# A change to a kernel

A Trainium2 kernel in raw Bass. Each change is traced through the code before it is run; then its result is given, and at the end why.

## The inputs

The reference program's inputs, by name, type and shape:

~~~text
x: float32 [1250, 1024]
src: int32 [20000]
dst: int32 [20000]
edge_type_8: int32 [20000]
L0_gnn_weight: float32 [8, 1024, 1024]
L0_gnn_root: float32 [1024, 1024]
L0_gnn_bias: float32 [1024]
L0_gnn_w_gate: float32 [2048, 1024]
L0_gnn_b_gate: float32 [1024]
L1_gnn_W: float32 [1024, 1024]
L1_gnn_b: float32 [1024]
~~~

## The kernel

This version passes the check below. Parts that the changes do not touch are left out, as marked.

~~~python
import concourse.bass as bass
from concourse import mybir
from contextlib import ExitStack
F32 = mybir.dt.float32
F32R = mybir.dt.float32r
F16 = mybir.dt.float16
BF16 = mybir.dt.bfloat16
I32 = mybir.dt.int32
I16 = mybir.dt.int16
ALU = mybir.AluOpType
ACT = mybir.ActivationFunctionType
AXIS_X = mybir.AxisListType.X
P = 128
N, D, R, E = 1250, 1024, 8, 20000
NT = (N + P - 1) // P
NPAD = NT * P
LAST = N - (NT - 1) * P
KT = D // P
HW = 512
EPART, ECOL = 125, E // 125
PAIR = 2 * P
NPAIR = (E + NT * (PAIR - 1)) // PAIR
ETILES = 2 * NPAIR
NKEY = NT * R
# ... lines 25 to 27 left out
UNITS_Y = 2 * R
TILES_BODY = 2 * NT
SUBSTEPS = 2 * TILES_BODY
YROWS = R * NPAD
NCOL = NPAD // 2
# ... lines 33 to 45 left out
def one_each(eng, at, step, last=None):
    body, s0 = at
    with eng.Fori(body, body + 2) as i:
        for n in range(SUBSTEPS):
            step(i, s0 + n, [((i - body) * SUBSTEPS + n, n)])
        if last is not None:
            last((i - body) * SUBSTEPS + (SUBSTEPS - 1), SUBSTEPS - 1)
# ... lines 53 to 55 left out
    if last is not None:
        last(NPAIR - 1, rest - 1)
def dense(eng, body, step, last=None):
    with eng.Fori(body, body + 2) as i:
        for s in range(SUBSTEPS):
            step(i, s, [((i - body) * DENSE + n, n) for n in DENSE_PAIRS[s]])
        if last is not None:
            last((i - body) * DENSE + (DENSE - 1), DENSE - 1)
# ... lines 64 to 70 left out
class Chain:
    def __init__(self, eng, sem):
        self.eng, self.sem, self.at, self.steps = eng, sem, 0, 0
    def link(self, ins):
        ins.then_inc(self.sem, 1)
        self.at = self.at + 1
        self.steps += 1
        self.eng.wait_ge(self.sem, self.at)
    def enter(self, turn, per_turn):
        self.before, self.steps = self.at, 0
        self.at = turn * per_turn + self.before
    def leave(self, turns, per_turn):
        assert self.steps == per_turn, (self.steps, per_turn)
        self.at = self.before + turns * per_turn
def gnn_resnorm_kernel(nc, x, src, dst, edge_type, w_rel, w_root, b_root, w_gate, b_gate, w_gcn, b_gcn, out):
    def dram(name, shape, dt=F32):
        return nc.dram_tensor(name, shape, dt, kind="Internal").ap()
    y_d = dram("y", ((UNITS_Y + 4) * NPAD, HW))
    agg_d = dram("agg", (NPAD, HW))
    x1_d = dram("x1", (NPAD, D))
    count_d = dram("edge_count", (P, NT * NPAD), I16)
    hhi_d = dram("h_hi", (KT * P, D))
    hlo_d = dram("h_lo", (KT * P, D))
    rec_d = dram("records", (P * ETILES, 4), I32)
    inv_d = dram("inverse_count", (P * NKEY, 1))
    ctx = ExitStack()
    with ctx:
# ... lines 98 to 100 left out
        for name, size in (("xt_hi", KT * NPAD * 4), ("xt_lo", KT * NPAD * 4), ("w_hi", 32 * KB), ("w_lo", 32 * KB),
                           ("work", 28 * KB), ("split_hi", 8 * KB), ("split_lo", 8 * KB), ("raw_w", 4 * KB),
# ... lines 103 to 105 left out
        def place(name, shape, dt, where, skip=0):
            return nc.alloc_sbuf_tensor_at(name, shape, dt, offset=at[where] + skip)
# ... lines 108 to 113 left out
            base += (size + 31) // 32 * 32
            return t
        XHI = place("XHI", [P, KT * NPAD], F32R, "xt_hi")
        XLO = place("XLO", [P, KT * NPAD], F32R, "xt_lo")
        WHI = place("WHI", [P, 2 * KT * HW], F32R, "w_hi")
        WLO = place("WLO", [P, 2 * KT * HW], F32R, "w_lo")
        WORK = place("WORK", [P, 7 * D], F32, "work")
        SPHI = place("SPHI", [P, 2 * D], F32R, "split_hi")
        SPLO = place("SPLO", [P, 2 * D], F32R, "split_lo")
        STAGE = place("STAGE", [P, 2, HW], F32, "stage")
        ONEHOT = place("ONEHOT", [P, 2, 2, P], F32R, "onehot")
        xhi = XHI[:, :].rearrange("p (k n) -> p k n", k=KT)
        xlo = XLO[:, :].rearrange("p (k n) -> p k n", k=KT)
        GCN = 2 * KT * HW
        gcn_hi = XHI[:, 0:GCN].rearrange("p (k n) -> p k n", k=KT)
# ... lines 129 to 135 stand in the diff
        gcn_raw = place("GCNRAW", [P, GCN], F32, "xt_lo")[:, :].rearrange("p (k n) -> p k n", k=KT)
        whi = WHI[:, :].rearrange("p (b k n) -> p b k n", b=2, k=KT)
        wlo = WLO[:, :].rearrange("p (b k n) -> p b k n", b=2, k=KT)
        hhi = WHI[:, :].rearrange("p (s n) -> p s n", s=KT)
        hlo = WLO[:, :].rearrange("p (s n) -> p s n", s=KT)
        sp_hi = SPHI[:, :].rearrange("p (r e n) -> p r e n", r=2, e=2)
        sp_lo = SPLO[:, :].rearrange("p (r e n) -> p r e n", r=2, e=2)
        HST_HI = place("HST_HI", [P, D], F32R, "stage")
        HST_LO = place("HST_LO", [P, D], F32R, "xt_hi", (UT + D) * 4)
        CIN = [place("CIN0", [P, NPAD], I16, "stage"), place("CIN1", [P, NPAD], I16, "raw_w")]
        U = WORK[:, 0:NT * HW].rearrange("p (g n) -> p g n", g=NT)
        COUNT = WORK[:, 0:NT * NPAD // 2].bitcast(I16).rearrange("p (g n) -> p g n", g=NT)
        RAW2 = place("RAW2", [P, 2, HW], F32, "raw_w")
        RAW3 = place("RAW3", [P, 2, HW], F32, "early")
# ... lines 150 to 156 stand in the diff
        GATE = place("GATE", [P, D], F32, "split_hi", 4 * D)[:, :]
        X1 = place("X1", [P, D], F32, "split_lo", 4 * D)[:, :]
        HLAST = place("HLAST", [P, 2, D], F32R, "work")
        res = [WORK[:, (2 + b) * D:(3 + b) * D] for b in range(2)]
        result = [WORK[:, (5 + b) * D:(6 + b) * D] for b in range(2)]
        CHUNK = 16
        KEYHOT = place("KEYHOT", [P, 2, CHUNK, NKEY], F16, "split_hi")
        LOCHOT = place("LOCHOT", [P, 2, CHUNK, P], F16, "split_lo")
        DSTHOT = place("DSTHOT", [P, 4, NCOL], BF16, "split_hi")
        SRCHOT = place("SRCHOT", [P, 4, P], BF16, "split_hi", 4 * NCOL * 2)
        TALLY = place("TALLY", [P, 2, NCOL], I32, "split_lo")
        WORTH = place("WORTH", [P, ETILES], F32, "raw_w")
        PADREC = place("PADREC", [P, ETILES, 4], I32, "split_hi")
        MEMB = WORK[0:EPART, 0:NT * ECOL].rearrange("p (g c) -> p g c", g=NT)
        SCAN = [WORK[0:EPART, (1 + b) * NT * ECOL:(2 + b) * NT * ECOL].rearrange("p (g c) -> p g c", g=NT) for b in range(2)]
        def temp(n, dt=F32):
            return WORK[0:EPART, NT * ECOL + n * ECOL:NT * ECOL + (n + 1) * ECOL].bitcast(dt)
        T_SRC, T_DST, T_TYPE, T_LOC, T_GRP, T_GRPF = temp(0, I32), temp(1, I32), temp(2, I32), temp(3, I32), temp(4, I32), temp(5)
# ... lines 175 to 177 left out
        EARLIER = WORK[0:EPART, 3 * NT * ECOL:3 * NT * ECOL + EPART]
        ONES = WORK[0:EPART, 3 * NT * ECOL + P:3 * NT * ECOL + 2 * P]
        KEY = place("KEY", [EPART, ECOL], F32, "onehot")
        REC = place("REC", [P, ETILES, 4], I32, "records")
        W_EDGE = place("W_EDGE", [P, ETILES], F32, "records", 16 * ETILES)
        RREC = place("RREC", [P, 2, RING, 4], I32, "records", 20 * ETILES)
        IOTA = small("IOTA", [P, P], F16)
        IDENT = small("IDENT", [P, P], F32)
# ... lines 186 to 188 left out
        DINV = small("DINV", [P, NT], F32)
        SRC_LOC = place("SRC_LOC", [P, ETILES], F32, "early")
        CELL = place("CELL", [P, ETILES], F32, "early", 4 * ETILES)
        ADDR = place("ADDR", [EPART, ECOL], I32, "early", 8 * ETILES)
        COLS = place("COLS", [P, NCOL], F16, "early", 8 * ETILES + 4 * ECOL)
        INV = place("INV", [P, NKEY], F32, "early", 8 * ETILES + 4 * ECOL + 2 * NCOL)
# ... lines 195 to 197 left out
        STATS = small("STATS", [P, 2, 6], F32)
# ... lines 199 to 204 left out
        PG = ctx.enter_context(nc.psum_tensor("PG", [P, 4, HW], F32))
        PM = ctx.enter_context(nc.psum_tensor("PM", [P, 4, HW], F32))
        def sem(name):
            return ctx.enter_context(nc.semaphore(name))
# ... lines 209 to 215 left out
        w_split = sem("w_split")
# ... lines 217 to 234 left out
        w_ready = sem("w_ready")
        deg_ready = sem("deg_ready")
        dinv_ready = sem("dinv_ready")
        hot_ready = sem("hot_ready")
        cells_done = sem("cells_done")
        cells_taken = sem("cells_taken")
        cells_added = sem("cells_added")
        count_out = sem("count_out")
        work_clear = sem("work_clear")
        got = [sem(f"got{b}") for b in range(ROWS)]
        msg_hi = sem("msg_hi")
        msg_split = sem("msg_split")
        pair_ready = sem("pair_ready")
        pair_done = sem("pair_done")
        pair_added = sem("pair_added")
# ... lines 250 to 255 stand in the diff
        gate_ready = sem("gate_ready")
        u_ready = sem("u_ready")
        u_turned = sem("u_turned")
        u_hi = sem("u_hi")
        u_split = sem("u_split")
        tanh_done = sem("tanh_done")
        z_done = sem("z_done")
        z_read = sem("z_read")
        x1_ready = sem("x1_ready")
        x1_turned = sem("x1_turned")
        x1_hi = sem("x1_hi")
        x1_split = sem("x1_split")
        x1_out = sem("x1_out")
        var_ready = sem("var_ready")
        rstd_ready = sem("rstd_ready")
        h_done = sem("h_done")
        h_hi = sem("h_hi")
        h_split = sem("h_split")
# ... lines 274 to 279 stand in the diff
        res_in = [sem(f"res_in{b}") for b in range(2)]
        bias1_in = sem("bias1_in")
        out_ready = sem("out_ready")
        out_done = [sem(f"out_done{b}") for b in range(2)]
        passed_pool = sem("passed_pool")
        passed_dve = sem("passed_dve")
        dve_chain = sem("dve_chain")
        pool_chain = sem("pool_chain")
        block = ctx.enter_context(nc.Block())
        def after(eng, s, value):
            if not (isinstance(value, int) and value <= 0):
                eng.wait_ge(s, value)
        @block.sync
        def _(sp):
            def load_w(raw, b, weight, h):
                for c in range(2):
                    rows = weight[c * (D // 2):(c + 1) * (D // 2), h * HW:(h + 1) * HW]
                    sp.dma_start(raw[:, c * (KT // 2):(c + 1) * (KT // 2), :],
                                 rows.rearrange("(k p) n -> p k n", p=P)).then_inc(w_in[b], 16)
            def load_unit(n, b, weight, h):
                sp.wait_ge(gemm_done, (n - 1) * NT)
                load_w(wraw[:, b, :, :], b, weight, h)
            def load_x(t):
                if t >= 2:
                    sp.wait_ge(x_turned, 2 * (t - 1))
                rows = min(P, N - t * P)
                sp.dma_start(XIN[0:rows, t % 2, :], x[t * P:t * P + rows, :]).then_inc(x_in[t % 2], 16)
            def first_unit(k):
                sp.dma_start(wraw[:, 0, k, :], w_rel[0][k * P:(k + 1) * P, 0:HW]).then_inc(w0_in[k], 16)
# ... lines 309 to 314 left out
            for temp_i, a in ((T_SRC, src), (T_DST, dst), (T_TYPE, edge_type)):
                sp.dma_start(temp_i, a.rearrange("(p c) -> p c", p=EPART)).then_inc(edges_in, 16)
# ... lines 317 to 321 left out
            for h in range(2):
                with sp.Fori(1 - h, R // 2) as i:
# ... lines 324 to 326 left out
            for n, (weight, h) in enumerate([(w_root, 0), (w_root, 1), (w_gate[D:2 * D], 0), (w_gate[D:2 * D], 1),
                                             (w_gate[0:D], 0)]):
                load_unit(UNITS_Y + n, n % 2, weight, h)
            root_d, gate_d = (y_d[u * NPAD:(u + 2) * NPAD, :].rearrange("(h n) c -> n h c", h=2) for u in (UNITS_Y, UNITS_Y + 2))
            def load_root(t):
                sp.dma_start(ROOT.rearrange("p (h n) -> p h n", h=2), root_d[bass.ds(t * P, P), :, :]).then_inc(u_in, 16)
            def load_u(t):
                after(sp, u_ready, t)
                sp.dma_start(SUMS, agg_d[bass.ds(t * P, P), :]).then_inc(u_in, 16)
                load_root(t)
            def load_z(t):
                after(sp, x1_ready, t)
                sp.dma_start(GATE.rearrange("p (h n) -> p h n", h=2), gate_d[bass.ds(t * P, P), :, :]).then_inc(z_in, 16)
                if isinstance(t, int) and t == NT - 1:
                    sp.dma_start(XROWS[0:LAST, :], x[t * P:N, :]).then_inc(z_in, 16)
                else:
                    sp.dma_start(XROWS, x[bass.ds(t * P, P), :]).then_inc(z_in, 16)
# ... lines 344 to 353 stand in the diff
            sp.dma_start(BIAS_GATE[:, :], b_gate.partition_broadcast(P)).then_inc(bias_gate_in, 16)
            for b in range(2):
                sp.wait_ge(y_out[b], 16 * (UNITS_Y + 4) * NT // 2)
            load_z(0)
            load_w(gcn_raw[:, :, 0:HW], 0, w_gcn, 0)
            sp.wait_ge(w_split, (UNITS_Y + 6) * KT)
            load_w(gcn_raw[:, :, HW:D], 1, w_gcn, 1)
            load_u(2)
            with sp.Fori(0, NT - 3) as i:
                load_z(i + 1)
                load_u(i + 3)
            load_z(NT - 2)
            load_z(NT - 1)
            sp.wait_ge(z_done, NT)
            for s in range(KT):
                sp.wait_ge(h_out, 32 * (s + 1))
                sp.dma_start(hhi[:, s, :].bitcast(F32), hhi_d[s * P:(s + 1) * P, :]).then_inc(h_in[s], 16)
                sp.dma_start(hlo[:, s, :].bitcast(F32), hlo_d[s * P:(s + 1) * P, :]).then_inc(h_in[s], 16)
            def load_c(d, b):
                after(sp, c_split, d - 1)
                sp.dma_start(CIN[b][:, :], count_d[:, bass.ds(d * NPAD, NPAD)]).then_inc(c_in[b], 16)
            def load_res(d, b):
                after(sp, out_ready, d - 1)
                sp.dma_start(res[b], x1_d[bass.ds(d * P, P), :]).then_inc(res_in[b], 16)
            for b in range(2):
                load_c(b, b)
            sp.wait_ge(x1_out, 16 * NT)
            sp.wait_ge(h_done, NT)
            sp.dma_start(BIAS_GCN[:, :], b_gcn.partition_broadcast(P)).then_inc(bias1_in, 16)
            for b in range(2):
                load_res(b, b)
            with sp.Fori(1, NT // 2) as i:
                for b in range(2):
                    load_c(2 * i + b, b)
                    load_res(2 * i + b, b)
        @block.gpsimd
        def _(pool):
            chain = Chain(pool, pool_chain)
            link = chain.link
            link(nc.gpsimd.memset(IDENT[:, :], 0.0))
            nc.gpsimd.affine_select(out=IDENT[:, :], in_=IDENT[:, :], compare_op=ALU.not_equal, fill=1.0, base=0,
                                    pattern=[[-1, P]], channel_multiplier=1).then_inc(consts, 1)
# ... lines 396 to 399 left out
            link(nc.gpsimd.memset(EARLIER, 1.0))
# ... lines 401 to 406 left out
            link(nc.gpsimd.memset(WGOT[:, :, :], 0.0))
# ... lines 408 to 462 left out
            turns_w = ETILES // (2 * RING)
# ... lines 464 to 475 left out
            for run in range(2):
# ... lines 477 to 479 left out
                def gather_half(i, b, peeled, run=run):
                    if not (peeled and run == 0):
                        after(pool, msg_split, i * (2 * RING) + (run * ETILES + b * RING - RING))
# ... lines 483 to 485 left out
                    for j in range(RING):
                        tile = i * (2 * RING) + (run * ETILES + b * RING + j)
                        after(pool, msg_split, tile - (ROWS - 1))
                        pool.sem_inc(passed_pool, 1)
                        pool.indirect_dma_start(
                            out=raw[j % ROWS], out_offset=None, in_=y_d[0:(run + 1) * YROWS, :],
                            in_offset=bass.IndirectOffsetOnAxis(ap=IDX[:, b, j:j + 1], axis=0),
                            bounds_check=(run + 1) * YROWS - 1, oob_is_err=False).then_inc(got[j % ROWS], 16)
                if run == 0:
                    pool.wait_ge(w_ready, 2 * turns_w)
                for b in range(2):
                    if run == 0 and b == 0:
                        gather_half(0, b, True)
                    else:
                        gather_half(0, b, False)
                with pool.Fori(1, turns_w) as i:
                    for b in range(2):
                        gather_half(i, b, False)
                if run == 0:
                    pool.wait_ge(pair_added, NPAIR + AHEAD)
# ... lines 506 to 513 stand in the diff
            def rstd(t):
                pool.wait_ge(var_ready, t + 1)
                nc.gpsimd.tensor_tensor(RSTD[:, :], VAR[:, :], MINUS_HALF[:, 0:1], ALU.pow).then_inc(rstd_ready, 1)
            add_root(0)
            add_root(1)
            pool.wait_ge(bias_gate_in, 16)
            add_gate(0)
            rstd(0)
            add_root(2)
            with pool.Fori(0, NT - 3) as i:
                add_gate(i + 1)
                rstd(i + 1)
                add_root(i + 3)
            for t in (NT - 2, NT - 1):
                add_gate(t)
                rstd(t)
# ... lines 530 to 534 left out
        def _(pe):
            def turn_x(t):
# ... lines 537 to 539 left out
                for half in range(2):
                    g = 2 * t + half
                    after(pe, x_split, g - 3)
                    for j in range(4):
                        k = 4 * half + j
                        last = pe.transpose(PM[:, g % 4, j * P:(j + 1) * P], XIN[:, t % 2, k * P:(k + 1) * P], IDENT[:, :])
                    last.then_inc(x_turned, 1)
            def gemm(i, jt, b, first_unit=False):
# ... lines 548 to 550 left out
                if b == 0:
                    if t == 0 and not first_unit:
                        pe.wait_ge(w_split, i * (2 * KT) + KT * (j + 1))
# ... lines 554 to 556 left out
                for k in range(4 * b, 4 * b + 4):
                    if first_unit and t == 0:
                        pe.wait_ge(w_split, k + 1)
                    for n, (lhs, rhs) in enumerate(((xhi, whi), (xhi, wlo), (xlo, whi))):
                        last = pe.matmul(PG[:, bank, :], lhs[:, k, t * P:(t + 1) * P], rhs[:, j % 2, k, :],
                                         start=(k == 0 and n == 0), stop=(k == KT - 1 and n == 2))
                if b == 1:
                    last.then_inc(gemm_done, 1)
            def count_pair(pair, n):
                pe.wait_ge(hot_ready, pair + 1)
                pe.wait_ge(cells_taken, pair + (AHEAD - 1))
                for e in range(2):
                    for h in range(2):
                        last = pe.matmul(PM[:, 2 * (n % 2) + h, 0:NCOL // 2], SRCHOT[:, (2 * n + e) % 4, :],
                                         DSTHOT[:, (2 * n + e) % 4, h * (NCOL // 2):(h + 1) * (NCOL // 2)],
                                         start=(e == 0), stop=(e == 1))
                last.then_inc(cells_done, 1)
            def message_pair(pair, n, run):
                pair = pair + run * NPAIR
                pe.wait_ge(pair_ready, pair * 2 + 2)
                pe.wait_ge(msg_split, pair * 2 + 2)
                pe.wait_ge(pair_added, pair - 1 + AHEAD)
                for e in range(2):
                    for a, part in enumerate((sp_hi, sp_lo)):
                        last = pe.matmul(PM[:, n % 2, :], ONEHOT[:, n % 2, e, :], part[:, n % 2, e, :],
                                         start=(e == 0 and a == 0), stop=(e == 1 and a == 1))
                last.then_inc(pair_done, 1)
# ... lines 584 to 593 left out
            for jt in range(TILES_BODY):
# ... lines 595 to 600 left out
                if jt == 14:
# ... lines 602 to 604 left out
                    pe.matmul(PM[:, 1, 0:NT], WORK[0:EPART, 3 * NT * ECOL + P:3 * NT * ECOL + 2 * P], T10[0:EPART, 0, :],
                              start=True, stop=True).then_inc(offsets, 1)
            for jt in range(TILES_BODY):
                gemm(1, jt, 0)
                gemm(1, jt, 1)
                if 1 <= jt <= ECOL // CHUNK:
                    c = jt - 1
                    pe.wait_ge(chunk_ready, c + 1)
                    for e in range(CHUNK):
                        last = pe.matmul(PM[:, 3, 0:NKEY], LOCHOT[0:EPART, c % 2, e, :], KEYHOT[0:EPART, c % 2, e, :],
                                         start=(c == 0 and e == 0), stop=(c == ECOL // CHUNK - 1 and e == CHUNK - 1))
                    last.then_inc(chunk_done, 1)
            plain((2, 0), COUNT_AT, steps(None))
            one_each(pe, COUNT_AT, steps(count_pair))
            plain(phase_end(COUNT_AT), RUN0_AT, steps(None))
            one_each(pe, RUN0_AT, steps(lambda pair, n: message_pair(pair, n, 0)))
            plain(phase_end(RUN0_AT), (RUN1_BODY, 0), steps(None))
            dense(pe, RUN1_BODY, steps(lambda pair, n: message_pair(pair, n, 1)))
            def turn_u(t):
                pe.wait_ge(u_ready, t + 1)
                after(pe, u_split, t)
                for k in range(KT):
                    last = pe.transpose(PM[:, k // 4, (k % 4) * P:(k % 4 + 1) * P], USUM[:, k * P:(k + 1) * P], IDENT[:, :])
                last.then_inc(u_turned, 1)
            def gate(t):
# ... lines 630 to 638 stand in the diff
                last.then_inc(z_done, 1)
            def turn_x1(t):
                pe.wait_ge(x1_ready, t + 1)
                after(pe, x1_split, t)
                for k in range(KT):
                    last = pe.transpose(PM[:, 2 + k // 4, (k % 4) * P:(k % 4 + 1) * P], X1[:, k * P:(k + 1) * P], IDENT[:, :])
                last.then_inc(x1_turned, 1)
            def conv_in(t):
# ... lines 647 to 655 stand in the diff
                last.then_inc(h_done, 1)
            pe.wait_ge(w_split, (UNITS_Y + 5) * KT)
            turn_u(0)
            gate(0)
            turn_u(1)
            gate(1)
            turn_x1(0)
            turn_u(2)
            conv_in(0)
            turn_x1(1)
            with pe.Fori(1, NT - 2) as i:
                gate(i + 1)
                turn_u(i + 2)
                conv_in(i)
                turn_x1(i + 1)
            gate(NT - 1)
            conv_in(NT - 2)
# ... lines 673 to 698 stand in the diff
            with pe.Fori(1, NT // 2) as i:
                for b in range(2):
                    conv(2 * i + b, b, False)
        @block.scalar
        def _(act):
            def x_high(t):
                for half in range(2):
                    g = 2 * t + half
                    act.wait_ge(x_turned, g + 1)
                    nc.scalar.activation(xhi[:, 4 * half:4 * half + 4, t * P:(t + 1) * P],
                                         PM[:, g % 4, :].rearrange("p (k n) -> p k n", k=4), ACT.Copy).then_inc(x_hi, 1)
            def w_high(k, high, raw):
                nc.scalar.activation(high[:, k, :], raw[:, k, :], ACT.Copy).then_inc(w_hi, 1)
            def evac(i, jt):
                q = i * TILES_BODY + jt
# ... lines 714 to 716 left out
                nc.scalar.activation(STAGE[:, b, :], PG[:, jt % 4, :], ACT.Copy).then_inc(evac_done, 1)
# ... lines 718 to 729 left out
            def msg_high(pair, n, run):
                for e in range(2):
                    act.wait_ge(got[(2 * n + e) % ROWS], pair * 4 + (run * NPAIR * 4 + 16 - 4 * (n % 4)))
                    if e == 0:
                        act.wait_ge(pair_done, pair + (run * NPAIR - 1 + AHEAD))
                    act.wait_ge(w_ready, 2 * (ETILES // (2 * RING)))
                    nc.scalar.activation(sp_hi[:, n % 2, e, :], raw[(2 * n + e) % ROWS], ACT.Copy,
# ... lines 737 to 778 left out
            def gate_high():
                act.wait_ge(w_in[1], (UNITS_Y + 6) // 2 * 32)
                for k in range(KT):
                    w_high(k, whi[:, 1, :, :], wraw[:, 1, :, :])
            def gcn_high(h):
                cols = slice(h * HW, (h + 1) * HW)
                act.wait_ge(w_in[h], (UNITS_Y + 7 + h) // 2 * 32)
                for k in range(KT):
                    w_high(k, gcn_hi[:, :, cols], gcn_raw[:, :, cols])
            def u_high(t):
                act.wait_ge(u_turned, t + 1)
                after(act, z_done, t)
                for half in range(2):
                    nc.scalar.activation(ut_hi[:, half * HW:(half + 1) * HW], PM[:, half, :], ACT.Copy).then_inc(u_hi, 1)
            def tanh_u(t):
                act.wait_ge(u_ready, t + 1)
                after(act, x1_ready, t)
                nc.scalar.activation(TANH, USUM, ACT.Tanh).then_inc(tanh_done, 1)
            def h_high(t, d0, d1):
                act.wait_ge(h_done, t + 1)
                act.wait_ge(dinv_ready, 1)
                for half, d_ap in ((0, d0), (1, d1)):
                    nc.scalar.activation(d_ap, PG[:, 2 + half, :], ACT.Copy, scale=DINV[:, bass.ds(t, 1)]).then_inc(h_hi, 1)
# ... lines 802 to 819 left out
            for b in range(2):
                act.wait_ge(y_out[b], 16 * (UNITS_Y + 4) * NT // 2)
            def tile_body(t, staged):
                if t_in(t + 2):
                    u_high(t + 2)
                if staged:
                    after(act, h_out, t * 32)
                    h_high(t, HST_HI[:, 0:HW], HST_HI[:, HW:D])
                else:
                    place_h = HLAST[:, 0, :] if t == NT - 2 else ut_hi
                    h_high(t, place_h[:, 0:HW], place_h[:, HW:D])
# ... lines 831 to 836 left out
            def t_in(t):
                return not isinstance(t, int) or t < NT
# ... lines 839 to 859 left out
        def _(dve):
            chain = Chain(dve, dve_chain)
            link = chain.link
            V = nc.vector
            def x_low(t):
                for half in range(2):
# ... lines 866 to 869 left out
                    V.tensor_tensor(dst_ap, PM[:, g % 4, :].rearrange("p (k n) -> p k n", k=4), hi_ap,
                                    ALU.subtract).then_inc(x_split, 1)
            def w_low(m, k, high, low, raw):
                dve.wait_ge(w_hi, m + 1)
                V.tensor_tensor(low[:, k, :], raw[:, k, :], high[:, k, :].bitcast(F32), ALU.subtract).then_inc(w_split, 1)
# ... lines 875 to 879 left out
            def edge_fields():
                dve.wait_ge(edges_in, 48)
                V.tensor_scalar(T_GRP, T_DST, 7, None, ALU.logical_shift_right)
                link(V.tensor_scalar(T_LOC, T_DST, P - 1, None, ALU.bitwise_and))
                V.tensor_copy(T_GRPF, T_GRP)
                V.tensor_copy(T_LOCF, T_LOC)
                link(V.tensor_copy(REC[0:EPART, 0:ECOL, 2].bitcast(F32), T_LOC))
                link(V.scalar_tensor_tensor(KEY[:, :], T_GRPF, float(R), T_TYPE, ALU.mult, ALU.add))
                V.scalar_tensor_tensor(REC[0:EPART, 0:ECOL, 1], T_LOCF, float(NKEY), KEY[:, :], ALU.mult, ALU.add)
                V.scalar_tensor_tensor(REC[0:EPART, 0:ECOL, 0], T_TYPE, float(NPAD), T_SRC, ALU.mult, ALU.add)
                link(V.tensor_copy(REC[0:EPART, 0:ECOL, 3], T_SRC))
            def membership():
                for g in range(NT):
                    last = V.tensor_scalar(MEMB[:, g, :], T_GRPF, float(g), None, ALU.is_equal)
                link(last)
            def scan_step(n):
# ... lines 896 to 898 left out
                link(V.tensor_tensor(b[:, :, s:ECOL], a[:, :, s:ECOL], a[:, :, 0:ECOL - s], ALU.add))
            SCANS = (ECOL - 1).bit_length()
            PREFIX = SCAN[(SCANS - 1) % 2]
            def group_starts():
                dve.wait_ge(offsets, 1)
                link(V.tensor_scalar(T10I[:, :], PM[:, 1, 0:NT], float(PAIR - 1), None, ALU.add))
                link(V.tensor_scalar(T10I[:, :], T10I[:, :], 8, 8, ALU.logical_shift_right, ALU.logical_shift_left))
                link(V.tensor_copy(T10[:, 1, :], T10I[:, :]))
                link(V.memset(T10[:, 2, 0:1], 0.0))
                for g in range(1, NT):
                    link(V.tensor_tensor(T10[:, 2, g:g + 1], T10[:, 2, g - 1:g], T10[:, 1, g - 1:g], ALU.add))
                link(V.scalar_tensor_tensor(T10[0:EPART, 3, :], PM[0:EPART, 0, 0:NT], -1.0, T10[0:EPART, 2, :], ALU.add, ALU.add))
            def positions_a():
                link(V.tensor_tensor(PREFIX, PREFIX, T10[0:EPART, 3, :].unsqueeze(2).to_broadcast([EPART, NT, ECOL]), ALU.add))
                link(V.tensor_tensor(PREFIX, PREFIX, MEMB, ALU.mult))
            def positions_b():
                link(V.tensor_reduce(O_POS, PREFIX.rearrange("p g c -> p c g"), AXIS_X, ALU.add))
                link(V.tensor_copy(O_POSI, O_POS))
                V.tensor_scalar(O_LANE, O_POSI, P - 1, None, ALU.bitwise_and)
                link(V.tensor_scalar(O_TILE, O_POSI, 7, None, ALU.logical_shift_right))
                V.scalar_tensor_tensor(ADDR[:, :], O_LANE, float(ETILES), O_TILE, ALU.mult, ALU.add).then_inc(pos_ready, 1)
            def pair_groups():
                dve.wait_ge(consts, 7)
                link(V.memset(PAIRSUM[:, 0, :], 0.0))
                for g in range(1, NT):
                    link(V.scalar_tensor_tensor(PAIRSUM[:, 0, :], PAIRSUM[:, 1, :], T10[0:1, 2, g:g + 1], PAIRSUM[:, 0, :],
                                                ALU.is_ge, ALU.add))
                link(V.tensor_copy(GROUP[:, :], PAIRSUM[:, 0, :]))
            def sort_step(n):
                if n == 0:
                    edge_fields()
                elif n == 1:
                    membership()
                elif n - 2 < SCANS:
                    scan_step(n - 2)
                elif n == SCANS + 2:
                    V.tensor_copy(T10[0:EPART, 0, :], PREFIX[:, :, ECOL - 1]).then_inc(rows_total, 1)
                elif n == 15:
                    group_starts()
                elif n == 16:
                    positions_a()
                elif n == 17:
                    positions_b()
                elif n == 18:
# ... lines 943 to 953 left out
            def inverse_counts():
                dve.wait_ge(chunk_done, ECOL // CHUNK)
                link(V.tensor_scalar(INV[:, :], PM[:, 3, 0:NKEY], 1.0, None, ALU.max))
                V.reciprocal(INV[:, :], INV[:, :]).then_inc(inv_ready, 1)
                link(V.tensor_reduce(DEG[:, :], PM[:, 3, 0:NKEY].rearrange("p (g r) -> p g r", g=NT), AXIS_X, ALU.add))
                V.tensor_scalar(DEG[:, :], DEG[:, :], 1.0, None, ALU.add).then_inc(deg_ready, 1)
            def count_setup():
                dve.wait_ge(sorted_in, 16)
                t_loc = WORK[:, 0:ETILES].bitcast(I32)
                t_grp = WORK[:, ETILES:2 * ETILES].bitcast(I32)
                V.tensor_scalar(t_loc, REC[:, :, 3], P - 1, None, ALU.bitwise_and)
                link(V.tensor_scalar(t_grp, REC[:, :, 3], 7, None, ALU.logical_shift_right))
                V.tensor_copy(SRC_LOC[:, :], t_loc)
                t_dst = WORK[:, 2 * ETILES:3 * ETILES].bitcast(I32)
                t_half = WORK[:, 3 * ETILES:4 * ETILES].bitcast(I32)
                t_odd = WORK[:, 4 * ETILES:5 * ETILES].bitcast(I32)
                link(V.tensor_copy(t_dst, REC[:, :, 2].bitcast(F32)))
                V.tensor_scalar(t_half, t_dst, 1, None, ALU.arith_shift_right)
                link(V.tensor_scalar(t_odd, t_dst, 1, None, ALU.bitwise_and))
                V.tensor_scalar(WORTH[:, :], t_odd, float(HIGH_CELL - 1), 1.0, ALU.mult, ALU.add)
                link(V.scalar_tensor_tensor(CELL[:, :], t_grp, float(P // 2), t_half, ALU.mult, ALU.add))
                link(V.memset(WORK[:, 0:NT * NPAD // 2].bitcast(I32), 0))
                for g in range(NT):
                    last = V.tensor_copy(COUNT[:, g, g * P:(g + 1) * P], IDENT[:, :])
                link(last)
            def count_hot(pair, n):
                dve.wait_ge(cells_done, pair + (AHEAD - 1))
                for e in range(2):
# ... lines 982 to 984 left out
                    last = V.tensor_scalar(DSTHOT[:, s, :], COLS[:, :], CELL[:, tile], WORTH[:, tile], ALU.is_equal, ALU.mult)
                last.then_inc(hot_ready, 1)
            def group_of(pair):
                return dve.value_load(GROUP[0:1, bass.ds(pair, 1)], min_val=0, max_val=NT - 1)
            def count_add(pair, n):
# ... lines 990 to 992 left out
                V.tensor_tensor(acc, acc, TALLY[:, n % 2, :].bitcast(I16), ALU.add).then_inc(cells_added, 1)
                dve.wait_ge(cells_added, pair + 1 + AHEAD)
            def msg_low(pair, n, run):
# ... lines 996 to 998 left out
                for e in range(2):
                    dve.wait_ge(msg_hi, pair * 2 + (2 * run * NPAIR + e + 1))
                    V.scalar_tensor_tensor(sp_lo[:, n % 2, e, :], raw[(2 * n + e) % ROWS], W_EDGE[:, bass.ds(pair * 2 + e, 1)],
                                           sp_hi[:, n % 2, e, :].bitcast(F32), ALU.mult, ALU.subtract).then_inc(msg_split, 1)
            def msg_add(pair, n, run):
# ... lines 1004 to 1006 left out
                V.tensor_tensor(acc, acc, PM[:, n % 2, :], ALU.add).then_inc(pair_added, 1)
                dve.wait_ge(pair_added, pair + (run * NPAIR + 1 + AHEAD))
            def steps(prepare, add):
                def step(i, s, pairs):
                    i, s = normal(i, s)
                    for pair, n in pairs:
                        prepare(pair, n)
                        if n > 0:
                            add(pair - 1, n - 1)
# ... lines 1016 to 1045 left out
            V.memset(WORK[:, 0:NT * HW], 0.0).then_inc(work_clear, 1)
            dve.wait_ge(work_clear, 1)
            plain(phase_end(COUNT_AT), RUN0_AT, nothing)
            def add0(pair, n):
                msg_add(pair, n, 0)
            def add1(pair, n):
                msg_add(pair, n, 1)
            one_each(dve, RUN0_AT, steps(lambda pair, n: msg_low(pair, n, 0), add0), add0)
            dve.wait_ge(agg_out, 16)
            V.tensor_scalar(REC[:, :, 0], REC[:, :, 0], float(YROWS), None, ALU.add)
            V.memset(WORK[:, 0:NT * HW], 0.0).then_inc(work_clear, 1)
            dve.wait_ge(work_clear, 2)
            plain(phase_end(RUN0_AT), (RUN1_BODY, 0), nothing)
            dense(dve, RUN1_BODY, steps(lambda pair, n: msg_low(pair, n, 1), add1), add1)
            def gate_low():
                for k in range(KT):
                    w_low((UNITS_Y + 5) * KT + k, k, whi[:, 1, :, :], wlo[:, 1, :, :], wraw[:, 1, :, :])
            def gcn_low(h):
                cols = slice(h * HW, (h + 1) * HW)
# ... lines 1065 to 1071 stand in the diff
            def make_u(t):
                dve.wait_ge(root_ready, t + 1)
                after(dve, u_turned, t)
                after(dve, tanh_done, t)
                V.tensor_tensor(USUM[:, 0:HW], SUMS, ROOT[:, 0:HW], ALU.add)
                V.tensor_tensor(USUM[:, HW:D], U[:, bass.ds(t, 1), :].rearrange("p a n -> p (a n)"), ROOT[:, HW:D],
                                ALU.add).then_inc(u_ready, 1)
            def u_low(t):
                dve.wait_ge(u_hi, t * 2 + 2)
                V.tensor_tensor(ut_lo[:, 0:HW], PM[:, 0, :], ut_hi[:, 0:HW].bitcast(F32), ALU.subtract)
                V.tensor_tensor(ut_lo[:, HW:D], PM[:, 1, :], ut_hi[:, HW:D].bitcast(F32), ALU.subtract).then_inc(u_split, 1)
            def norm(y, ready, t):
                for h in range(2):
                    last = V.bn_stats(STATS[:, h, :], y[:, h * HW:(h + 1) * HW])
                link(last)
                dve.sem_inc(passed_dve, 1)
                link(V.bn_aggr(MV[:, :], STATS[:, :, :].rearrange("p a b -> p (a b)")))
                V.tensor_scalar(VAR[:, :], MV[:, 1:2], EPS, None, ALU.add).then_inc(var_ready, 1)
                dve.wait_ge(rstd_ready, t + 1)
                V.tensor_scalar(y, y, MV[:, 0:1], RSTD[:, 0:1], ALU.subtract, ALU.mult).then_inc(ready, 1)
            def make_x1(t):
                dve.wait_ge(tanh_done, t + 1)
                dve.wait_ge(gate_ready, t + 1)
                V.tensor_tensor(TANH, TANH, XROWS, ALU.subtract)
                dve.wait_ge(z_done, t + 1)
                V.tensor_tensor(GATE[:, 0:HW], PG[:, 0, :], GATE[:, 0:HW], ALU.add)
                V.tensor_tensor(GATE[:, HW:D], PG[:, 1, :], GATE[:, HW:D], ALU.add).then_inc(z_read, 1)
# ... lines 1099 to 1101 left out
                link(V.tensor_tensor(GATE, GATE, TANH, ALU.mult))
                link(V.scalar_tensor_tensor(X1, XROWS, 2.0, GATE, ALU.mult, ALU.add))
                norm(X1, x1_ready, t)
            def h_low(t, high, low):
                dve.wait_ge(h_hi, t * 2 + 2)
                sc = DINV[:, bass.ds(t, 1)]
                V.scalar_tensor_tensor(low[:, 0:HW], PG[:, 2, :], sc, high[:, 0:HW].bitcast(F32), ALU.mult, ALU.subtract)
                V.scalar_tensor_tensor(low[:, HW:D], PG[:, 3, :], sc, high[:, HW:D].bitcast(F32), ALU.mult,
                                       ALU.subtract).then_inc(h_split, 1)
            def x1_low(t):
                dve.wait_ge(x1_hi, t * 2 + 2)
                V.tensor_tensor(SPLO[:, 0:HW], PM[:, 2, :], SPHI[:, 0:HW].bitcast(F32), ALU.subtract)
                V.tensor_tensor(SPLO[:, HW:D], PM[:, 3, :], SPHI[:, HW:D].bitcast(F32), ALU.subtract).then_inc(x1_split, 1)
# ... lines 1115 to 1122 left out
            gcn_low(0)
            x1_low(0)
            gcn_low(1)
            with dve.Fori(0, NT - 3) as i:
                chain.enter(i, X1_STEPS)
                u_low(i + 2)
                make_x1(i + 1)
                h_low(i, HST_HI[:, :], HST_LO[:, :])
                x1_low(i + 1)
                make_u(i + 3)
            chain.leave(NT - 3, X1_STEPS)
            u_low(NT - 1)
            make_x1(NT - 2)
            h_low(NT - 3, HST_HI[:, :], HST_LO[:, :])
            x1_low(NT - 2)
# ... lines 1138 to 1151 stand in the diff
                after(dve, out_done[b], (d - b) * 8)
                for h in range(2):
                    last = V.scalar_tensor_tensor(y[:, h * HW:(h + 1) * HW], PG[:, 2 * b + h, :], DINV[:, bass.ds(d, 1)],
                                                  BIAS_GCN[:, h * HW:(h + 1) * HW], ALU.mult, ALU.add)
                last.then_inc(conv_read, 1)
                dve.wait_ge(conv_read, d + 1)
# ... lines 1158 to 1164 stand in the diff
            def two_tiles(i):
                counts_split(2 * i + 2, 0)
                finish(2 * i + 1, 1)
                counts_split(2 * i + 3, 1)
# ... lines 1169 to 1177 stand in the diff
_OUTS = [((N, D), 'float32')]
def kernel(**inputs):
    import numpy as _np
    import concourse.bacc as _bacc
    from concourse import mybir as _mybir
    from concourse.bass_utils import run_bass_kernel_spmd as _run
    nc = _bacc.Bacc("TRN2", target_bir_lowering=False, num_devices=1)
    arrays, args = {}, []
    for name in _INS:
        a = _np.ascontiguousarray(inputs[name])
        arrays[f"in_{name}_dram"] = a
        args.append(nc.dram_tensor(f"in_{name}_dram", a.shape, _mybir.dt.from_np(a.dtype), kind="ExternalInput").ap())
    for i, (shape, dtype) in enumerate(_OUTS):
        dt = _mybir.dt.from_np(_np.dtype(dtype))
        args.append(nc.dram_tensor(f"out_{i}_dram", shape, dt, kind="ExternalOutput").ap())
# ... lines 1193 to 1195 left out
~~~

## The check

Each version is built for the chip and then run in the instruction-level simulator with its race detector on. The run must end, and the outputs must be finite and agree with the reference within bounds. A version can fail by a data race, a semaphore race, a deadlock, NaN or inf, wrong values, a read of memory that it has not written, or a refusal by the build. The simulator fills memory that was never written with NaN and refuses most reads of bytes that still belong to an earlier tile. The race detector takes semaphore waits and drains, with what follows from them, as order. Queue order serves between TensorE's matmuls and transposes, except in the row-tile case below; on another engine it does not order a compute instruction's write after an earlier compute instruction's read, whatever the distance. It also counts as data races, when nothing orders them, two engines on one PSUM bank and 32-partition quadrant, reads included; two matmuls from different row tiles of one tiling mode into one bank and quadrant; and two Pool instructions in which different Q7 cores both read or both write the same 16 partitions, the cores being counted from each operand's start partition. A wait on an engine's compute instruction covers its earlier compute instructions. Most reads of SBUF or PSUM bytes last written under another tensor's name are refused, padding included.

## Change 1, to the kernel above

~~~diff
--- before.py
+++ after.py
@@ -129,7 +129,6 @@
         gcn_lo = XLO[:, 0:GCN].rearrange("p (k n) -> p k n", k=KT)
         UT = GCN
         ut_hi, ut_lo = XHI[:, UT:UT + D], XLO[:, UT:UT + D]
-        BIAS_ROOT = place("BIAS_ROOT", [P, D], F32, "raw_w")
         BIAS_GATE = place("BIAS_GATE", [P, D], F32, "xt_lo", (UT + D) * 4)
         BIAS_GCN = place("BIAS_GCN", [P, D], F32, "xt_hi", 4 * NPAD * 4)
         wraw = place("WRAW", [P, 2 * KT * HW], F32, "w_lo")[:, :].rearrange("p (b k n) -> p b k n", b=2, k=KT)
@@ -150,7 +149,8 @@
         raw = [WORK[:, 5 * D + r * HW:5 * D + (r + 1) * HW] for r in range(4)] + [RAW2[:, 0, :], RAW2[:, 1, :], RAW3[:, 0, :], RAW3[:, 1, :]]
         ROWS = len(raw)
         XIN = WORK[:, 5 * D:7 * D].rearrange("p (r n) -> p r n", r=2)
-        USUM, ROOT = WORK[:, 5 * D:6 * D], WORK[:, 6 * D:7 * D]
+        BIAS_ROOT, ROOT = WORK[:, 5 * D:6 * D], WORK[:, 6 * D:7 * D]
+        USUM = place("USUM", [P, D], F32, "raw_w")[:, :]
         SUMS = place("SUMS", [P, HW], F32, "onehot")[:, :]
         XROWS = place("XROWS", [P, D], F32, "records")[:, :]
         TANH = place("TANH", [P, D], F32, "early")[:, :]
@@ -250,6 +250,7 @@
         agg_out = sem("agg_out")
         bias_in = sem("bias_in")
         bias_gate_in = sem("bias_gate_in")
+        sums0_in = sem("sums0_in")
         u_in = sem("u_in")
         z_in = sem("z_in")
         root_ready = sem("root_ready")
@@ -274,6 +275,7 @@
         h_out = sem("h_out")
         h_in = [sem(f"h_in{s}") for s in range(KT)]
         c_in = [sem(f"c_in{b}") for b in range(2)]
+        c_high = sem("c_high")
         c_split = sem("c_split")
         conv_done = sem("conv_done")
         conv_read = sem("conv_read")
@@ -344,10 +346,12 @@
             for b in range(2):
                 sp.wait_ge(y_out[b], 16 * (UNITS_Y + 2) * NT // 2)
             sp.wait_ge(agg_out, 16)
-            sp.wait_ge(msg_split, 2 * ETILES)
+            sp.wait_ge(msg_split, 2 * ETILES - (ROWS - 2))
+            sp.dma_start(BIAS_ROOT, b_root.partition_broadcast(P)).then_inc(bias_in, 16)
+            sp.wait_ge(msg_split, 2 * ETILES - (ROWS - 4))
             load_root(0)
-            sp.dma_start(BIAS_ROOT[:, :], b_root.partition_broadcast(P)).then_inc(bias_in, 16)
-            sp.dma_start(USUM[:, 0:HW], agg_d[0:P, :]).then_inc(u_in, 16)
+            sp.wait_ge(msg_split, 2 * ETILES - (ROWS - 6))
+            sp.dma_start(USUM[:, 0:HW], agg_d[0:P, :]).then_inc(sums0_in, 16)
             load_unit(UNITS_Y + 5, 1, w_gate[0:D], 1)
             load_u(1)
             sp.wait_ge(gemm_done, (UNITS_Y + 4) * NT)
@@ -506,8 +510,8 @@
                     pool.dma_start(agg_d[0:NPAD, :].rearrange("(g p) n -> p g n", p=P), U).then_inc(agg_out, 16)
             pool.wait_ge(bias_in, 16)
             def add_root(t):
-                pool.wait_ge(u_in, t * 32 + 32)
-                nc.gpsimd.tensor_tensor(ROOT, ROOT, BIAS_ROOT[:, :], ALU.add).then_inc(root_ready, 1)
+                pool.wait_ge(u_in, t * 32 + 16)
+                nc.gpsimd.tensor_tensor(ROOT, ROOT, BIAS_ROOT, ALU.add).then_inc(root_ready, 1)
             def add_gate(t):
                 pool.wait_ge(z_in, t * 32 + 32)
                 nc.gpsimd.tensor_tensor(GATE, GATE, BIAS_GATE[:, :], ALU.add).then_inc(gate_ready, 1)
@@ -630,9 +634,9 @@
                 pe.wait_ge(u_split, t + 1)
                 after(pe, z_read, t)
                 for h in range(2):
-                    if h == 1 and isinstance(t, int) and t == 0:
-                        pe.wait_ge(w_split, (UNITS_Y + 6) * KT)
                     for k in range(KT):
+                        if h == 1 and isinstance(t, int) and t == 0:
+                            pe.wait_ge(w_split, (UNITS_Y + 5) * KT + k + 1)
                         for n, (lhs, rhs) in enumerate(((ut_hi, whi), (ut_hi, wlo), (ut_lo, whi))):
                             last = pe.matmul(PG[:, h, :], lhs[:, k * P:(k + 1) * P], rhs[:, h, k, :],
                                              start=(k == 0 and n == 0), stop=(k == KT - 1 and n == 2))
@@ -647,9 +651,9 @@
                 pe.wait_ge(x1_split, t + 1)
                 after(pe, h_split, t)
                 for h in range(2):
-                    if isinstance(t, int) and t == 0:
-                        pe.wait_ge(w_split, (UNITS_Y + 7 + h) * KT)
                     for k in range(KT):
+                        if isinstance(t, int) and t == 0:
+                            pe.wait_ge(w_split, (UNITS_Y + 6 + h) * KT + k + 1)
                         for n, (lhs, rhs) in enumerate(((SPHI, gcn_hi), (SPHI, gcn_lo), (SPLO, gcn_hi))):
                             last = pe.matmul(PG[:, 2 + h, :], lhs[:, k * P:(k + 1) * P], rhs[:, k, h * HW:(h + 1) * HW],
                                              start=(k == 0 and n == 0), stop=(k == KT - 1 and n == 2))
@@ -673,26 +677,27 @@
             turn_x1(NT - 1)
             conv_in(NT - 1)
             def conv(d, b, first):
-                pe.wait_ge(c_split, d + 1)
+                pe.wait_ge(c_high, d + 1)
                 after(pe, conv_read, d - 1)
-                order = [KT, KT + 1] + list(range(KT))
-                for at_s, s in enumerate(order):
+                order = [KT] + list(range(KT)) + [KT + 1]
+                def h_parts(s):
+                    if s < KT:
+                        return hhi[:, s, :], hlo[:, s, :]
+                    return (HLAST[:, 0, :], HLAST[:, 1, :]) if s == KT else (ut_hi, ut_lo)
+                for s in order:
                     if first and s < KT:
                         pe.wait_ge(h_in[s], 32)
                     if first and s >= KT:
                         pe.wait_ge(h_split, s + 1)
-                    c_hi = XHI[:, b * NPAD + s * P:b * NPAD + (s + 1) * P]
-                    c_lo = XLO[:, b * NPAD + s * P:b * NPAD + (s + 1) * P]
-                    if s < KT:
-                        r_hi, r_lo = hhi[:, s, :], hlo[:, s, :]
-                    elif s == KT:
-                        r_hi, r_lo = HLAST[:, 0, :], HLAST[:, 1, :]
-                    else:
-                        r_hi, r_lo = ut_hi, ut_lo
-                    for n, (lhs, rhs) in enumerate(((c_hi, r_hi), (c_hi, r_lo), (c_lo, r_hi))):
+                    for n, part in enumerate(h_parts(s)):
                         for h in range(2):
-                            last = pe.matmul(PG[:, 2 * b + h, :], lhs, rhs[:, h * HW:(h + 1) * HW],
-                                             start=(at_s == 0 and n == 0), stop=(at_s == NT - 1 and n == 2))
+                            pe.matmul(PG[:, 2 * b + h, :], XHI[:, b * NPAD + s * P:b * NPAD + (s + 1) * P], part[:, h * HW:(h + 1) * HW],
+                                      start=(s == order[0] and n == 0), stop=False)
+                pe.wait_ge(c_split, d + 1)
+                for s in order:
+                    for h in range(2):
+                        last = pe.matmul(PG[:, 2 * b + h, :], XLO[:, b * NPAD + s * P:b * NPAD + (s + 1) * P],
+                                         h_parts(s)[0][:, h * HW:(h + 1) * HW], start=False, stop=(s == order[-1]))
                 last.then_inc(conv_done, 1)
             for b in range(2):
                 conv(b, b, b == 0)
@@ -1065,7 +1070,7 @@
                 for k in range(KT):
                     w_low((UNITS_Y + 6 + h) * KT + k, k, gcn_hi[:, :, cols], gcn_lo[:, :, cols], gcn_raw[:, :, cols])
             def make_first_u():
-                dve.wait_ge(u_in, 32)
+                dve.wait_ge(sums0_in, 16)
                 dve.wait_ge(root_ready, 1)
                 V.tensor_tensor(USUM[:, 0:HW], USUM[:, 0:HW], ROOT[:, 0:HW], ALU.add)
                 V.tensor_tensor(USUM[:, HW:D], U[:, 0, :], ROOT[:, HW:D], ALU.add).then_inc(u_ready, 1)
@@ -1138,14 +1143,18 @@
             make_x1(NT - 1)
             h_low(NT - 2, HLAST[:, 0, :], HLAST[:, 1, :])
             x1_low(NT - 1)
-            h_low(NT - 1, ut_hi, ut_lo)
-            def counts_split(d, b):
+            def counts_high(d, b):
                 dve.wait_ge(c_in[b], (d - b) * 8 + 16)
                 dve.wait_ge(h_done, NT)
                 after(dve, conv_done, d - 1)
-                hi = XHI[:, b * NPAD:(b + 1) * NPAD]
-                link(V.tensor_copy(hi, CIN[b][:, :]))
-                V.tensor_tensor(XLO[:, b * NPAD:(b + 1) * NPAD], CIN[b][:, :], hi.bitcast(F32), ALU.subtract).then_inc(c_split, 1)
+                V.tensor_copy(XHI[:, b * NPAD:(b + 1) * NPAD], CIN[b][:, :]).then_inc(c_high, 1)
+            def counts_low(d, b):
+                dve.wait_ge(c_high, d + 1)
+                V.tensor_tensor(XLO[:, b * NPAD:(b + 1) * NPAD], CIN[b][:, :], XHI[:, b * NPAD:(b + 1) * NPAD].bitcast(F32),
+                                ALU.subtract).then_inc(c_split, 1)
+            def counts_split(d, b):
+                counts_high(d, b)
+                counts_low(d, b)
             def finish(d, b):
                 y = result[b]
                 dve.wait_ge(conv_done, d + 1)
@@ -1158,7 +1167,9 @@
                 dve.wait_ge(res_in[b], (d - b) * 8 + 16)
                 link(V.scalar_tensor_tensor(y, y, 0.0, res[b], ALU.max, ALU.add))
                 norm(y, out_ready, d + NT)
-            counts_split(0, 0)
+            counts_high(0, 0)
+            h_low(NT - 1, ut_hi, ut_lo)
+            counts_low(0, 0)
             counts_split(1, 1)
             dve.wait_ge(bias1_in, 16)
             finish(0, 0)
@@ -1169,9 +1180,9 @@
                 finish(2 * i + 2, 0)
             two_tiles(0)
             with dve.Fori(1, NT // 2 - 1) as i:
-                chain.enter(i - 1, 8)
+                chain.enter(i - 1, 6)
                 two_tiles(i)
-            chain.leave(NT // 2 - 2, 8)
+            chain.leave(NT // 2 - 2, 6)
             finish(NT - 1, 1)
 _INS = ['x', 'src', 'dst', 'edge_type_8', 'L0_gnn_weight', 'L0_gnn_root', 'L0_gnn_bias', 'L0_gnn_w_gate', 'L0_gnn_b_gate',
         'L1_gnn_W', 'L1_gnn_b']
~~~

### Trace

1. Hunks in order.
- BIAS_ROOT leaves `raw_w` for `WORK[:, 5D:6D]`. USUM leaves that slice for a tensor of its own in `raw_w`.
- New semaphores are `sums0_in` and `c_high`.
- SP: the single wait for `msg_split` 2*ETILES becomes three staged waits, and the three loads are reordered.
- Pool: `add_root` waits `t * 32 + 16`.
- PE: `gate` and `conv_in` wait per k for tile 0. `conv` runs the high counts first and the low counts after `c_split`.
- DVE: `make_first_u` waits `sums0_in`. `counts_split` is cut in two, `h_low(NT - 1)` moves between the halves, and the chain step goes from 8 to 6.

2. Constants: NT = 10, KT = 8, NPAD = 1280, NPAIR = 88, ETILES = 176, ROWS = 8. The two runs give 352 `msg_split` increments. Since 176 is a multiple of 8, tiles 344..351 use raw[0]..raw[7].

3. Is BIAS_ROOT loaded over a live row? It covers raw[0] and raw[1], last used by tiles 344 and 345. The wait is 352 - 6 = 346, so both are split. `msg_low` waits `msg_hi`, so the ACT reads are covered too. ROOT covers raw[2] and raw[3], tiles 346 and 347, with wait 348. USUM[0:HW] covers raw[4], tile 348, and its wait is 350. USUM[HW:D] covers raw[5], tile 349. DVE writes it after `dve.wait_ge(sums0_in, 16)`, whose DMA started after 350. All close.

4. `u_in` values: `load_root(0)` gives 16, and each `load_u(t)` adds 32, so tile t needs 16 + 32t. This equals `t * 32 + 16`. `load_u(1)` waits `u_ready` 1, which needs `root_ready` 1, so no later increment can meet the wait for 16. `bias_in` is 16 from one DMA. Closed.

5. Names and bytes: BIAS_ROOT is a WORK slice that the DMA writes and Pool reads as WORK. USUM's halves are written under USUM by the DMA and DVE before `turn_u(0)`. `result[0]` later overwrites BIAS_ROOT. The last Pool read is `add_root(9)`, which `make_u(9)` waits for through `root_ready` on the same DVE. Closed.

6. Per-k waits in `gate(0)`, h = 1: k = 0 waits 21*8 + 1 = 169, and `w_low((UNITS_Y + 5) * KT + k, ...)` brings the count to 169 after slice 0. The last is 176. `conv_in(0)`: h = 0 waits 177..184 and h = 1 waits 185..192, matching `(UNITS_Y + 6 + h) * KT + k`. Each matmul reads slice k only. Closed.

7. `conv` arithmetic: the first loop does c_hi*r_hi and c_hi*r_lo for s = 8, 0..7, 9. The second does c_lo*r_hi. `start` holds only at s = 8, n = 0, once per bank for h = 0 and 1. `stop` holds at s = 9 of the low loop. The products are the same thirty per half.

8. Banks: `conv(0)` writes PG banks 0 and 1 while `h_low(9)` reads banks 2 and 3. `make_x1(9)` reads banks 0 and 1 and precedes `counts_high(0, 0)` on DVE, so `c_high` 1 covers it. `conv(1)` writes banks 2 and 3 after `conv(0)` waited `h_split` 10, which covers `h_low(9)` and, through `h_hi` 20, ACT. Closed.

9. Does the DVE reorder hang? `counts_high(0, 0)` needs `c_in[0]`, whose load needs `h_out` 256 (tiles 0..7) and `z_done` 10, not tile 9's `h_split`. `conv(0)` reaches s = 9 and waits `h_split` 10, which DVE gives next. For d = 2, `counts_high` waits `conv_done` 1; `conv(0)` needs only `c_split` 1. No cycle. `load_c(d)` waits `c_split` d - 1, after both reads of that CIN. `chain`: two links are gone per `two_tiles`, leaving one link plus two in `norm` for each of two `finish` calls, which is 6. Closed.

10. What else lives in `raw_w` after the move? `CIN = [place("CIN0", ..., "stage"), place("CIN1", [P, NPAD], I16, "raw_w")]`. CIN1 takes 2560 bytes, so it overlays USUM columns 0..639. Its first write is `load_c(1, 1)` on SP. `after(sp, c_split, 0)` is empty there, so the guards are `sp.wait_ge(z_done, NT)` and `h_out` up to 256. The later `x1_out` and `h_done` waits come after this load.

11. Last readers of USUM are `turn_u(9)` on PE and `tanh_u(9)` on ACT (`nc.scalar.activation(TANH, USUM, ACT.Tanh)`). `z_done` 10 comes from `gate(9)`, later on PE than `turn_u(9)`, so the PE read is covered. Is the ACT read covered? `gate(9)` waits `u_split` 10 (through `u_high(9)`) and `z_read` 9 (`make_x1(8)`, which waited `tanh_done` 9, meaning `tanh_u(8)`). Neither reaches `tanh_u(9)` unless it precedes `u_high(9)` on ACT.

12. Where is `tanh_u(9)` on ACT? Its call is left out, but its waits bound it. It waits `x1_ready` 9, from `make_x1(8)`, which follows `u_low(9)` on DVE, and `u_low(9)` needs `u_high(9)`. So `tanh_u(9)` must come after `u_high(9)`, or the passing code would hang. In `tile_body(7)` the printed next call after `u_high(9)` is `h_high(7)`, so `tanh_u(9)` is behind `h_high(7)` as well. Hence `h_hi` 16, and with it `h_low(7)` and `h_split` 8, do not cover it.

13. Does `h_out` 256 cover it? The store of h tile 7 is in left-out lines. It needs `h_split` 8, which is given before `x1_low(8)` and `make_x1(9)`. The only printed waiter on `tanh_done` 10 is `make_x1(9)`, after `x1_low(8)`. If ACT issues the store behind the tanh, that is queue order alone. A DMA's completion is no completion of an earlier activation, and by the check queue order outside TensorE does not order a write after an earlier compute instruction's read. No printed wait joins the two.

14. Before the change USUM lay under `result[0]`, first overwritten by DVE after `make_x1(9)` had waited `tanh_done` 10. `raw_w` then held BIAS_ROOT, whose last read reached SP through `root_ready`, `u_ready`, `turn_u(9)` and `z_done`. The swap therefore drops the chain that protected CIN1's bytes.

15. Weighing: counts, accumulation, banks and the new order of the count halves all close. What stays open is the DMA write of CIN1 against ACT's read of USUM in `tanh_u(9)`. In time the tanh would probably finish first, but nothing printed orders them. A left-out wait before the last h store could still do so, which keeps some doubt. The forecast is a data race in `raw_w`.

Verdict before the run: it fails with a data race (chance of passing: 36 in 100).

### Result

The version failed with a data race.

~~~text
RaceCondition: Single-core race (core 0)
WRITE(CIN1_65) without proper synchronization with prior op READ(USUM_68) which is Activation instruction #1139, but this WRITE is only synchronized with Activation instructions through #1135. The current op is SDMA packets on HWDGE queue of SP (qSPDynamicHW) engines 0,1,2,3,4,5,6,7,8,9,10,11,12,13,14,15 (#126 on engine 0).
Prior Instruction I-11664 : ACT Activation wait:S[x1_ready]>=R[Activation_tmp_11633] out=[dt.float32@TANH_71_set:[[1024, 128], [1, 1024]]] in=[dt.float32@USUM_68_set:[[1024, 128], [1, 1024]], 0, 1, 0] func=ActivationFunctionType.Tanh  update:S[tanh_done]++1
Current Instruction I-339 :  SP DMACopy out=[dt.int16@CIN1_65_set:[[1280, 128], [1, 1280]]] in=[dt.int16@edge_count_set+1280:[[12800, 128], [1, 1280]]] queue=qSPDynamicHW mode=Copy oob_is_err=True cce_op=AluOpType.bypass single_packet=False ant_dge_precooked=True  update:S[c_in1]+=16
~~~

## Trying a fix

Steps 10 to 14 found this fault. The message's SP instruction I-339 is `load_c(1, 1)` writing CIN1; ACT #1139 (I-11664) is the Tanh reading USUM, while that DMA is ordered only behind ACT through #1135. The repair makes SP wait for `tanh_done` NT before this load alone.

~~~diff
--- before.py
+++ after.py
@@ -380,6 +380,7 @@
                 after(sp, out_ready, d - 1)
                 sp.dma_start(res[b], x1_d[bass.ds(d * P, P), :]).then_inc(res_in[b], 16)
-            for b in range(2):
-                load_c(b, b)
+            load_c(0, 0)
+            sp.wait_ge(tanh_done, NT)
+            load_c(1, 1)
             sp.wait_ge(x1_out, 16 * NT)
             sp.wait_ge(h_done, NT)
~~~

`tanh_u(t)` increments `tanh_done` once per tile, so NT names the tanh of tile 9, the last ACT reader of USUM; the PE read is already behind `z_done`. That tanh needs `x1_ready` 9 and `u_ready` 10, neither of which needs the held load, so no deadlock is expected. Later CIN1 loads follow this one on SP. The other moved buffers close in the trace. Some doubt remains over left-out lines and a second race that the first hid. Chance of passing: 88 in 100.

The patched version passed the check.

The run confirms that the CIN1 write is now ordered behind the tanh of tile 9 and that no further fault shows in the simulator; the patched version was not run on a chip. The patch cures the fault. The new wait also stands ahead of every later SP load, but those already stood behind `sp.wait_ge(h_done, NT)`. That wait follows the tanh of tile 9 through `make_x1(9)`, `turn_x1(9)` and `conv_in(9)`, so only the load of CIN1 gains an order. `load_c(0, 0)` stays free, and the whole change is kept.

## Why change 1 failed

The rule comes from the stated check: a DMA's write needs an order made by semaphore waits or drains, with what follows from them, after each engine's earlier read of the bytes. In the passing kernel USUM's slice was first overwritten by DVE as `result[0]`, after `make_x1(9)` had waited for the tanh.

On a chip nothing printed holds this DMA back either: the Trainium skill's architecture page says engines synchronise only through semaphores. Counts landing in USUM before the tanh would corrupt row tile 9; whether timing allows it was not run.

The trace in hindsight. Steps 10 to 13 decided it, and they hold. Recounted: 1280 * 2 = 2560 bytes = 640 fp32 columns; `u_in` 16 + 32t; waits 346, 348 and 350; 169 to 176, 177 to 184, 185 to 192; `c_in[0]` and `h_out` 256; chain 2 * 3 = 6. Step 12 inferred the place of `tanh_u(9)` from its waits, and step 13 rested partly on left-out lines around the h stores; the message settles that none of them covers the tanh. Step 15's doubt is closed the same way.

To carry over. When a buffer moves to another region, list every other tensor placed there and, for the next writer of those bytes, find a wait that covers each engine reading the moved buffer, not just one of them.
